# A change to a kernel

A Trainium2 kernel in raw Bass. Each change is traced through the code before it is run; then its result is given, and at the end why.

## The inputs

From the reference program:

~~~python
kernel_name = 'mk_vit_tower_d2_tok_img1024_r4_d8ce14'
~~~

The reference program's inputs, by name, type and shape:

~~~text
x: float32 [16, 3, 96, 96]
L0_tok_W_lin: float32 [256, 768]
L0_tok_b_lin: float32 [256]
L0_tok_class_token: float32 [1, 1, 256]
L0_tok_position_embeddings: float32 [1, 37, 256]
L0_attn_w_q: float32 [256, 1024]
L0_attn_w_k: float32 [256, 1024]
L0_attn_w_v: float32 [256, 1024]
L0_attn_w_o: float32 [1024, 256]
L0_attn_rel_bias_table: float32 [32, 16]
L0_ffn_router_w: float32 [7, 256]
L0_ffn_w_gate: float32 [7, 256, 1024]
L0_ffn_w_up: float32 [7, 256, 1024]
L0_ffn_w_down: float32 [7, 1024, 256]
L0_ffn_sw_gate: float32 [1, 256, 1024]
L0_ffn_sw_up: float32 [1, 256, 1024]
L0_ffn_sw_down: float32 [1, 1024, 256]
L1_attn_W_delta: float32 [256, 256]
L1_attn_b_delta: float32 [256]
L1_attn_W_value: float32 [256, 256]
L1_attn_b_value: float32 [256]
L1_ffn_W_r: float32 [256, 256]
L1_ffn_W_k: float32 [256, 256]
L1_ffn_W_v: float32 [256, 256]
L1_ffn_mu_r: float32 [256]
L1_ffn_mu_k: float32 [256]
~~~

## The kernel

This version passes the check below. Parts that the changes do not touch are left out, as marked.

~~~python
import math
from contextlib import ExitStack
import numpy as np
import concourse.bass as bass
from concourse import mybir
F32 = mybir.dt.float32
F32R = mybir.dt.float32r
ACT = mybir.ActivationFunctionType
ALU = mybir.AluOpType
AX = mybir.AxisListType
P = 128
B = 16
# ... lines 13 to 15 left out
T = NP + 1
N = B * T
D = 256
KD = D // P
# ... lines 20 to 26 left out
KH = HID // P
E = 7
NX = E + 1
C = 2
NC = N // C
BC = B // C
NPC = BC * NP
PAIRS = B // 2
PPC = PAIRS // C
NT = 640
TT = NT // P
# ... lines 38 to 60 left out
FRONT = 12
BACK = KH * C - FRONT
YROWS = E * SLOTS
def pat(a, off, *dims):
    return bass.AP(a.tensor, a.offset + off, [list(a.ap[0])] + [list(d) for d in dims])
def vit_tower(nc, patches, w_lin, par, const, table, w_q, w_k, w_v, w_o, w_gate, w_up, w_down, w_l1, out):
    ctx = ExitStack()
    with ctx:
# ... lines 69 to 74 left out
        hT = sb("hT", KD * N)
        xnf = sb("xn_f32", KD * NT)
# ... lines 77 to 91 left out
        small = sb("small", 24)
# ... lines 93 to 100 left out
        PW = KF * NPC * C
# ... lines 102 to 118 left out
        bh_h, bh_l = cr[:, r0:r0 + BACK * NC], cr[:, r0 + BACK * NC:r0 + 2 * BACK * NC]
        r0 += 2 * BACK * NC
# ... lines 121 to 123 left out
        XW = B * (T + 1)
# ... lines 125 to 148 left out
        tmp = [vreg[:, o:o + KD * N] for o in [L1W + k * KD * N for k in range(4)] + [0, KD * N]]
        silu_k, prod_k = ptb[:, 2 * NC:4 * NC], sreg[:, 4 * G:4 * G + 2 * NC]
        silu_b, prod_b, wprod_b = (sreg[:, k * 2 * NC:(k + 1) * 2 * NC] for k in range(3))
        route = sreg[:, 4 * G + 2 * NC:3072]
        ex, sel = route[:, 0:35], route[:, 265:305]
        bias_q = ptb[:, 0:HEADS * T]
        cbe = ptb[:, 0:N]
        ident = cb[:, CB_ID:CB_ID + P]
        XT = [(0, 4, 4, 0), (4, 8, 7, 0), (8, 10, 7, 0)]
        assert XT[-1][1] == TT * KD
        LG0, POS0, TOT0 = 0, 48, 88
        def route_bank(t):
            return 7 if t < TA else 6
        count_i = ctx.enter_context(nc.sbuf_tensor("count_i", [P, 1], mybir.dt.int32))
        row_i = ctx.enter_context(nc.sbuf_tensor("row_i", [P, 2 * TT], mybir.dt.uint32))
        s = {n: sem(n) for n in (
            "d_par d_const d_table d_l1 d_out "
            "const_set pad_set gap_set bias_mm bias_ev d_bias tok_hi tok_lo tok_mm cls_set h_ready "
            "ln_mean ln_xc ln_sq ln_var ln_log ln_rs ln_xn ln_hi ln_lo "
            "v_mm v_ev_act v_ev_dve q_mm k_mm q_ev k_ev sc_mm sc_ev maxed shifted expd summed recip normed "
            "pt_mm pt_ev ctx_mm ctx_hi ctx_lo wo_mm "
            "d_zero d_rows d_x1 d_x2 xt_mm xt_ok sel_set pos_mm count_set rows_set acc_ok acc1_ok "
            "g_mm g_silu g_mul g_hi g_lo xg_mm g_xh g_xl g_y y_ok r_scaled mixed spread_mm hot_ok slot_ok yw_hi yw_lo merged "
            "b_mm b_silu b_mul b_hi b_lo b_dn "
# ... lines 173 to 179 stand in the diff
        w_lo = [sem(f"w_lo{i}") for i in range(3)]
        HALVES = ("g0", "u0", "g1", "u1")
        PARTS = HALVES + ("dn",)
        d_e = {n: sem(f"d_{n}") for n in PARTS}
        hi_e = {n: sem(f"hi_{n}") for n in PARTS}
        lo_e = {n: sem(f"lo_{n}") for n in PARTS}
        d_y = [sem(f"d_y{i}") for i in range(2)]
        d_back = [sem(f"d_back{t}") for t in range(TT)]
        def bank(k, cols=512, off=0):
            return ps[:, k, off:off + cols]
        def chunk(a, c, width=N):
            return pat(a, c * NC, [width, KD], [1, NC])
        def piece(a, n, rows=KH):
            if n == "dn":
                return a[:, 2 * W1:2 * W1 + rows * D]
            return pat(a[:], (n[0] == "u") * W1 + int(n[1]) * (HID // 2), [HID, KD], [1, HID // 2])
        def tokens(t):
            return min(P, N - t * P)
        def unit(u):
            return (u // KH, u % KH) if u < KH else (1, u - KH + KH * C - FRONT if u < FRONT else u - FRONT)
        def image(half, j, b, a):
# ... lines 201 to 221 left out
        def _(sp):
            for i in range(3):
                for o, x, n in ((wlin_s, w_lin, KF * D // 3), (patch_s, patches, PW // 3)):
                    sp.dma_start(o[:, i * n:(i + 1) * n], x[:, i * n:(i + 1) * n]).then_inc(d_patch[i], 16)
            sp.dma_start(pb[:], par).then_inc(s["d_par"], 16)
            sp.dma_start(cb[:], const).then_inc(s["d_const"], 16)
            sp.dma_start(tb[0:BUCKETS, :], table).then_inc(s["d_table"], 16)
# ... lines 229 to 232 left out
            sp.dma_start(part(2).rearrange("p (k n) -> p k n", k=KD), rows(w_v, KD)).then_inc(d_w[2], 16)
            sp.dma_start(part(1).rearrange("p (k n) -> p k n", k=KD), rows(w_k, KD)).then_inc(d_w[1], 16)
            sp.dma_start(part(0).rearrange("p (k n) -> p k n", k=KD), rows(w_q, KD)).then_inc(d_w[0], 16)
            sp.wait_ge(w_lo[2], 1)
            sp.wait_ge(s["up_lo"], 1)
            sp.dma_start(part(2).rearrange("p (k n) -> p k n", k=HP), rows(w_o, HP)).then_inc(d_w[2], 16)
            sp.wait_ge(s["bias_ev"], 2)
            sp.wait_ge(s["gap_set"], 1)
            for b2 in range(2):
                sp.dma_start(bias[b2 * RT:b2 * RT + T, :], bias_q[0:T, :]).then_inc(s["d_bias"], 16)
            sp.dma_start(xrows[0:E * SLOTS, :].rearrange("(p r) n -> p (r n)", p=P).rearrange("p (a b) -> p a b", b=P),
                         pat(zero[:], 0, [0, E * SLOTS * D // P // P], [1, P])).then_inc(s["d_zero"], 16)
            sp.dma_start(yrows[YROWS - SLOTS:YROWS, :].rearrange("(p r) n -> p (r n)", p=P).rearrange("p (a b) -> p a b", b=P),
                         pat(zero[:], 0, [0, SLOTS * D // P // P], [1, P])).then_inc(s["d_zero"], 16)
            def load(n, e, rows=KH):
                x = e % NX
                if n == "dn":
                    sp.dma_start(piece(ws, n, rows).rearrange("p (k n) -> p k n", k=rows),
                                 w_down[x].rearrange("(k p) n -> p k n", p=P)[:, 0:rows, :]).then_inc(d_e[n], 16)
                else:
                    w, j = (w_gate if n[0] == "g" else w_up), int(n[1])
                    sp.dma_start(piece(ws, n),
                                 w[x].rearrange("(k p) n -> p k n", p=P)[:, :, j * (HID // 2):(j + 1) * (HID // 2)]
                                 ).then_inc(d_e[n], 16)
            def reload(n, e, rows=KH):
                sp.wait_ge(lo_e[n], e)
                load(n, e, rows)
            sp.wait_ge(w_lo[0], 1)
            sp.wait_ge(s["up_lo"], 3)
            load("g0", 0)
            sp.wait_ge(w_lo[1], 1)
            sp.wait_ge(s["up_lo"], 2)
            load("u0", 0)
            load("g1", 0)
            load("u1", 0)
            sp.wait_ge(w_lo[2], 2)
            load("dn", 0)
            for n in HALVES:
                reload(n, 1)
            reload("dn", 1)
            sp.wait_ge(s["d_rows"], 16 * 2 * TT)
            sp.dma_start(x_rows[:, 0:G].rearrange("p (s n) -> p s n", s=ST),
                         xrows[0:SLOTS, :].rearrange("(s p) n -> p s n", p=P)).then_inc(s["d_x1"], 16)
            sp.dma_start(x_rows[:, G:E * G].rearrange("p (s n) -> p s n", n=D),
                         xrows[SLOTS:E * SLOTS, :].rearrange("(s p) n -> p s n", p=P)).then_inc(s["d_x2"], 16)
            for n in HALVES:
                reload(n, 2)
            for e in range(2, E):
                reload("dn", e)
                for n in HALVES:
                    reload(n, e + 1)
            reload("dn", E)
            reload("g0", NX)
            reload("u0", NX)
            sp.wait_ge(s["xg_mm"], E - 1)
            sp.dma_start(l1_s, w_l1).then_inc(s["d_l1"], 16)
            reload("dn", NX, KH // 2)
            for c in range(C):
                sp.wait_ge(s["out_ok"], KD * (c + 1))
                sp.dma_start(out.rearrange("(m p) n -> p m n", p=P)[:, :, c * NC:(c + 1) * NC],
                             chunk(tmp[5], c)).then_inc(s["d_out"], 16)
            sp.wait_ge(s["d_out"], 16 * C)
        @block.gpsimd
        def _(pool):
            g = nc.gpsimd
            g.memset(ones[:], 1.0 / D).then_inc(s["const_set"], 1)
            g.memset(zero[:], 0.0).then_inc(s["const_set"], 1)
            g.memset(eps[:], EPS).then_inc(s["const_set"], 1)
            for a in (xnf, xh, xl):
                g.memset(pat(a[:], N, [NT, KD], [1, NT - N]).bitcast(F32), 0.0).then_inc(s["pad_set"], 1)
            g.memset(bias[0:QR, :], 0.0).then_inc(s["gap_set"], 1)
            g.memset(sreg[0:QR, 0:3 * SC], 0.0).then_inc(s["gap_set"], 1)
            def half_low(n, e):
                pool.wait_ge(hi_e[n], e + 1)
                g.tensor_tensor(piece(wl, n), piece(ws, n), piece(wh, n).bitcast(F32),
                                ALU.subtract).then_inc(lo_e[n], 1)
            def down_low(e, rows=KH):
                pool.wait_ge(hi_e["dn"], e + 1)
                g.tensor_tensor(piece(wl, "dn", rows), piece(ws, "dn", rows), piece(wh, "dn", rows).bitcast(F32),
                                ALU.subtract).then_inc(lo_e["dn"], 1)
            for p in (2, 1, 0):
                r = slice(p * W1 + W1 // 2, (p + 1) * W1)
                pool.wait_ge(w_hi[p], 2 if p == 2 else 1)
                if p == 0:
                    pool.wait_ge(s["ln_lo"], 1)
                g.tensor_tensor(wl[:, r], ws[:, r], wh[:, r].bitcast(F32), ALU.subtract).then_inc(s["up_lo"], 1)
            for t in range(2 * HP + 1):
# ... lines 320 to 324 left out
                if t >= 1:
# ... lines 326 to 328 left out
                    g.tensor_tensor(sc, sc, pat(stat[0:QR, :], (u % 3) * 24 + 16, [1, 8], [0, T]),
                                    ALU.mult).then_inc(s["normed"], 1)
# ... lines 331 to 373 left out
            with pool.Else():
                def dense_expert(e):
                    def weigh(u):
                        pool.wait_ge(s["gate_mul"], e * 16 + (u + 1 - BACK))
                        pool.wait_ge(s["hid_lo"], e * 16 + (u - 1 - BACK))
                        g.tensor_tensor(wprod_b[:, (u % 2) * NC:(u % 2 + 1) * NC],
                                        prod_b[:, (u % 2) * NC:(u % 2 + 1) * NC],
                                        cbe[:, (u // 8) * NC:(u // 8 + 1) * NC], ALU.mult).then_inc(s["weighted"], 1)
                    def low(u):
                        pool.wait_ge(s["hid_hi"], e * 16 + (u + 1 - BACK))
                        g.tensor_tensor(hid_l[:, (u % 4) * NC:(u % 4 + 1) * NC],
                                        wprod_b[:, (u % 2) * NC:(u % 2 + 1) * NC],
                                        hid_h[:, (u % 4) * NC:(u % 4 + 1) * NC].bitcast(F32),
                                        ALU.subtract).then_inc(s["hid_lo"], 1)
                    weigh(0)
                    for u in range(1, 16):
                        weigh(u)
                        low(u - 1)
                    low(15)
                for i in range(2):
                    g.memset(wprod_b[:, i * NC:(i + 1) * NC], 0.0).then_inc(s["weighted"], 1)
                pool.wait_ge(s["cb_ev"], 2 * E)
                pool.wait_ge(s["weighted"], 2)
                def weighted_expert(e):
                    g.tensor_copy(cbe, cbc[:, bass.ds((e - 1) * N, N)]).then_inc(s["cbe_set"], 1)
                    pool.wait_ge(s["cbe_set"], e)
                    dense_expert(e)
                weighted_expert(1)
                with pool.Fori(2, NX) as e:
                    half_low("u0", e)
                    half_low("u1", e)
                    weighted_expert(e)
# ... lines 406 to 411 stand in the diff
            def log_exp_tables():
                a.preload_act_table_set("natural_log_exp_and_others")
            log_exp_tables()
            def w_high(p, n):
                a.activation(wh[:, p * W1:p * W1 + n], ws[:, p * W1:p * W1 + n], ACT.Copy).then_inc(w_hi[p], 1)
            for i in range(3):
                act.wait_ge(d_patch[i], 32)
                for k in (2 * i, 2 * i + 1):
                    for o, x, n in ((wh, wlin_s, D), (patch_h, patch_s, B * NP)):
                        a.activation(o[:, k * n:(k + 1) * n], x[:, k * n:(k + 1) * n], ACT.Copy).then_inc(s["tok_hi"], 1)
            act.wait_ge(d_w[2], 16)
            for k in range(KD):
                r = slice(2 * W1 + k * INNER, 2 * W1 + (k + 1) * INNER)
                a.activation(wh[:, r], ws[:, r], ACT.Copy).then_inc(w_hi[2], 1)
            act.wait_ge(d_w[1], 16)
            w_high(1, W1)
            def preload(func, j):
                a.activation(small[:, 8 + j:9 + j], eps[:, 0:1], func)
            def square(L, c):
                act.wait_ge(s["ln_xc"], 2 * L + c + 1)
                a.activation(chunk(sq[:], c), chunk(xc[:], c), ACT.Square).then_inc(s["ln_sq"], 1)
            def root(L, c):
# ... lines 434 to 437 left out
                a.activation(r, r, ACT.Exp, scale=-0.5).then_inc(s["ln_rs"], 1)
            def high(L, c):
                act.wait_ge(s["ln_xn"], 2 * L + c + 1)
                a.activation(chunk(xh[:], c, NT), chunk(xnf[:], c, NT), ACT.Copy).then_inc(s["ln_hi"], 1)
# ... lines 442 to 454 left out
            def v_evac(pair):
                act.wait_ge(s["v_mm"], 2 * pair + 1)
                a.activation(v_half(pair, 0), ps[0:VR, v_bank(pair, 0), :], ACT.Copy).then_inc(s["v_ev_act"], 1)
            for pair in range(PPC):
                v_evac(pair)
            def q_evac(n):
# ... lines 461 to 464 left out
                a.activation(qb[:, (hp % 2) * NT + c * NC:(hp % 2) * NT + (c + 1) * NC], bank(qk_bank(n), NC),
                             ACT.Copy).then_inc(s["q_ev"], 1)
            def k_evac(n):
# ... lines 468 to 471 left out
                a.activation(kb[:, (hp % 2) * N + c * NC:(hp % 2) * N + (c + 1) * NC], bank(qk_bank(n) + 1, NC),
                             ACT.Copy).then_inc(s["k_ev"], 1)
# ... lines 474 to 476 left out
            for t in range(2 * HP + 2):
                if t >= 2:
# ... lines 479 to 482 left out
                    a.activation(pat(ptb[0:VR, :], (v % 2) * NC, [T, 8], [1, T]),
                                 pat(ps[0:VR, 2, :], 0, [RT, 8], [1, T]), ACT.Copy).then_inc(s["pt_ev"], 1)
# ... lines 485 to 496 left out
                if t >= 2:
                    act.wait_ge(s["ctx_mm"], v + 1)
                    hp, c = v // 2, v % 2
                    a.activation(context_of(ctx_h, hp, c), context_banks(), ACT.Copy).then_inc(s["ctx_hi"], 1)
            def piece_high(n, e, rows=KH):
                act.wait_ge(d_e[n], e * 16 + 16)
                a.activation(piece(wh, n, rows), piece(ws, n, rows), ACT.Copy).then_inc(hi_e[n], 1)
            def shared_down_high(i, done):
                h = slice(2 * W1 + i * W1 // 2, 2 * W1 + (i + 1) * W1 // 2)
                act.wait_ge(d_e["dn"], 16)
                a.activation(wh[:, h], ws[:, h], ACT.Copy).then_inc(done, 1)
# ... lines 508 to 515 left out
            def silu(e, u):
                done = 0 if isinstance(e, int) and e == 0 else e * 16 - BACK
# ... lines 518 to 522 left out
            def shared_high(u):
# ... lines 524 to 526 left out
                a.activation(hid_h[:, (u % 4) * NC:(u % 4 + 1) * NC], prod_b[:, (u % 2) * NC:(u % 2 + 1) * NC],
                             ACT.Copy).then_inc(s["hid_hi"], 1)
            def tokens_copy(i):
                n0, n1, b, o = XT[i]
                act.wait_ge(s["xt_mm"], i + 1)
                a.activation(xt_f[:, n0 * P:n1 * P], bank(b, (n1 - n0) * P, o), ACT.Copy).then_inc(s["xt_ok"], 1)
# ... lines 533 to 555 left out
            def rows_high(e):
                act.wait_ge(s["xg_mm"], e)
                src = bank(0) if e == 1 else pat(bank(4), SLOTS, [512, KD], [1, SLOTS])
                a.activation(xg(e)[0], src, ACT.Copy).then_inc(s["g_xh"], 1)
# ... lines 560 to 565 left out
            def last_high(*parts):
                act.wait_ge(s["d_l1"], 16)
                for i in parts:
                    r = slice(i * KD * D, (i + 1) * KD * D)
                    a.activation(last_part(i)[0], l1_s[:, r], ACT.Copy).then_inc(s["l1_hi"], 1)
# ... lines 571 to 574 left out
            def back_high(i):
                act.wait_ge(s["b_mul"], i + 1)
                a.activation(bh_h[:, i * NC:(i + 1) * NC], prod_k[:, (i % 2) * NC:(i % 2 + 1) * NC],
                             ACT.Copy).then_inc(s["b_hi"], 1)
            def scale_second(t):
                n = tokens(t)
                act.wait_ge(d_back[t], 32)
                a.activation(back1[0:n, t * D:(t + 1) * D], back1[0:n, t * D:(t + 1) * D], ACT.Copy,
                             scale=tok_w[0:n, TT + t:TT + t + 1]).then_inc(s["r_scaled"], 1)
            def back():
                back_silu(0)
                back_silu(1)
                for i in range(BACK):
                    back_high(i)
                    if i + 2 < BACK:
                        back_silu(i + 2)
            def dense_expert(e):
                def high(u):
                    act.wait_ge(s["weighted"], e * 16 + (u - 13))
                    act.wait_ge(s["dn_mm"], e * 16 + (u - 3 - BACK))
                    a.activation(hid_h[:, (u % 4) * NC:(u % 4 + 1) * NC], wprod_b[:, (u % 2) * NC:(u % 2 + 1) * NC],
                                 ACT.Copy).then_inc(s["hid_hi"], 1)
# ... lines 597 to 602 left out
            with act.If(act.value_load(count_i[0:1, 0:1]) <= SLOTS):
                def gathered_expert(e):
# ... lines 605 to 609 left out
                    def high(i):
                        act.wait_ge(s["g_mul"], x * 4 + (i + 1))
                        a.activation(gh_h[:, i * G:(i + 1) * G], prod_g[:, (i % 2) * G:(i % 2 + 1) * G],
                                     ACT.Copy).then_inc(s["g_hi"], 1)
# ... lines 614 to 636 left out
                    if final:
                        act.wait_ge(s["slot_ok"], 2)
                        for st in range(ST):
                            a.activation(yw_h[:, st * D:(st + 1) * D], bank(4 + st, D), ACT.Copy,
                                         scale=slot_w[:, st:st + 1]).then_inc(s["yw_hi"], 1)
# ... lines 642 to 646 left out
                    a.activation(y_s[:, o:o + D], bank(4, D), ACT.Copy).then_inc(s["y_ok"], 1)
# ... lines 648 to 665 left out
            with act.Else():
                def all_high(e):
                    act.wait_ge(s["gate_mul"], e * 16 - BACK)
                    for n in HALVES:
                        piece_high(n, e)
                    act.wait_ge(s["dn_mm"], e * 16 - BACK)
# ... lines 672 to 677 left out
                act.wait_ge(s["gate_mul"], NX * 16 - BACK)
                piece_high("g0", NX)
                piece_high("u0", NX)
                act.wait_ge(s["dn_mm"], NX * 16 - BACK)
                piece_high("dn", NX, KH // 2)
                back()
                last_high(*range(5))
            def sigmoid_tables():
                a.preload_act_table_set("sigmoid_and_others")
            log_exp_tables()
            square(2, 0)
            root(2, 0)
            high(2, 0)
            square(2, 1)
            root(2, 1)
            sigmoid_tables()
            high(2, 1)
            def deltas(c):
                for m in range(KD):
                    i = KD * c + m
                    act.wait_ge(s["ra_mm"], 2 * i + 1)
                    a.activation(tmp[0][:, m * N + c * NC:m * N + (c + 1) * NC], bank(4 + i, NC), ACT.Sigmoid,
                                 bias=pb[:, PB_BD + m:PB_BD + m + 1]).then_inc(s["ra_sig"], 1)
                for m in range(KD):
# ... lines 702 to 722 stand in the diff
                for m in range(KD):
                    i = KD * c + m
                    act.wait_ge(s["rk_mm"], 4 * c + 3 + m)
                    a.activation(tmp[0][:, m * N + c * NC:m * N + (c + 1) * NC], bank(4 + i, NC),
                                 ACT.Sigmoid).then_inc(s["r_sig"], 1)
            deltas(0)
            deltas(1)
            log_exp_tables()
# ... lines 731 to 749 stand in the diff
        def _(dve):
            v = nc.vector
            chain = [0]
            def link(ins):
                chain[0] += 1
                ins.then_inc(s["dve_chain"], 1)
                dve.wait_ge(s["dve_chain"], chain[0])
            def sub(o, x, hi):
                return v.tensor_tensor(o, x, hi.bitcast(F32), ALU.subtract)
            def w_low(p, n):
                return sub(wl[:, p * W1:p * W1 + n], ws[:, p * W1:p * W1 + n],
                           wh[:, p * W1:p * W1 + n]).then_inc(w_lo[p], 1)
            for k in range(KF):
                for j, (o, x, h, n) in enumerate(((wl, wlin_s, wh, D), (patch_l, patch_s, patch_h, B * NP))):
                    r = slice(k * n, (k + 1) * n)
                    dve.wait_ge(s["tok_hi"], 2 * k + j + 1)
                    sub(o[:, r], x[:, r], h[:, r]).then_inc(s["tok_lo"], 1)
            dve.wait_ge(s["d_par"], 16)
            link(v.tensor_tensor(small[:, 0:KD], pb[:, PB_CLS:PB_CLS + KD],
                                 pat(pb[:], PB_POS, [T, KD]), ALU.add))
            v.tensor_copy(pat(hT[:], 0, [N, KD], [T, B]),
                          pat(small[:], 0, [1, KD], [0, B])).then_inc(s["cls_set"], 1)
            for i, (m, c) in enumerate(MC):
                dve.wait_ge(s["tok_mm"], i + 1)
                v.scalar_tensor_tensor(out=pat(hT[:], m * N + c * NC + 1, [T, BC], [1, NP]),
                                       in0=bank(4 + i, NPC).rearrange("p (b n) -> p b n", b=BC),
                                       scalar=pb[:, PB_BLIN + m:PB_BLIN + m + 1],
                                       in1=pat(pb[:], PB_POS + m * T + 1, [0, BC], [1, NP]),
                                       op0=ALU.add, op1=ALU.add).then_inc(s["h_ready"], 1)
            def centre(L, c):
                dve.wait_ge(s["ln_mean"], 2 * L + c + 1)
                v.tensor_tensor(chunk(xc[:], c), chunk(hT[:], c), pat(mean_bank(L, c), 0, [0, KD], [1, NC]),
                                ALU.subtract).then_inc(s["ln_xc"], 1)
            def normal(L, c):
                dve.wait_ge(s["ln_rs"], 2 * L + c + 1)
                v.tensor_tensor(chunk(xnf[:], c, NT), chunk(xc[:], c), pat(rstd[:], c * NC, [0, KD], [1, NC]),
                                ALU.mult).then_inc(s["ln_xn"], 1)
            def low(L, c):
                dve.wait_ge(s["ln_hi"], 2 * L + c + 1)
                sub(chunk(xl[:], c, NT), chunk(xnf[:], c, NT), chunk(xh[:], c, NT)).then_inc(s["ln_lo"], 1)
            def norm(L):
# ... lines 791 to 794 left out
                for c in range(C):
# ... lines 796 to 817 left out
            for t in range(2 * HP + 3):
                if t < 2 * HP:
# ... lines 820 to 823 left out
                    v.tensor_tensor(pat(sreg[0:QR, :], (t % 3) * SC, [4 * T2, 2], [T2, 4], [1, T]),
                                    pat(ps[0:QR, 0, :], 0, [512, 2], [T, 4], [1, T]),
                                    pat(bias[0:QR, :], 2 * hp * T, [T, 2], [0, 4], [1, T]),
                                    ALU.add).then_inc(s["sc_ev"], 1)
# ... lines 828 to 835 left out
                if 1 <= t <= 2 * HP:
# ... lines 837 to 839 left out
                    v.tensor_reduce(sm, tiles8(u), AX.X, ALU.add).then_inc(s["summed"], 1)
# ... lines 841 to 848 left out
            def add_attention(i):
# ... lines 850 to 852 left out
                v.tensor_tensor(hT[:, r], hT[:, r], bank(6 - 2 * c + m, NC), ALU.add).then_inc(s["h_ready"], 1)
# ... lines 854 to 875 left out
            def take_logits(i, t0, t1):
                dve.wait_ge(s["rt_mm"], i)
                link(v.tensor_copy(lg[:, t0 * 8:t1 * 8], bank(route_bank(t0), (t1 - t0) * 8, LG0 + t0 * 8)))
            def rank_experts(t0, t1):
# ... lines 880 to 883 left out
                link(v.tensor_tensor(pat(gt, 0, *three), pat(lg, t0 * 8, *jj), pat(lg, t0 * 8, *ee), ALU.is_gt))
                link(v.tensor_tensor(pat(eq, 0, *three), pat(lg, t0 * 8, *jj), pat(lg, t0 * 8, *ee), ALU.is_equal))
                link(v.tensor_tensor(pat(eq, 0, *three), pat(eq, 0, *three),
                                     pat(cb[:], CB_TRI, [0, n], [E, E], [1, E]), ALU.mult))
                link(v.tensor_tensor(gt[:, 0:n * 49], gt[:, 0:n * 49], eq[:, 0:n * 49], ALU.add))
                link(v.tensor_reduce(rank[:, r], pat(gt, 0, [E, n * E], [1, E]), AX.X, ALU.add))
                link(v.tensor_scalar(selm[:, r], rank[:, r], 1.5, None, ALU.is_lt))
                v.tensor_tensor(pat(sel, t0 * 8, [8, n], [1, E]), pat(selm, t0 * E, [E, n], [1, E]),
                                pat(rcb, RB_REAL + t0, [1, n], [0, E]), ALU.mult).then_inc(s["sel_set"], 1)
            def shift_logits():
                link(v.tensor_reduce(mx5, pat(lg, 0, [8, TT], [1, E]), AX.X, ALU.max))
                v.tensor_tensor(pat(ex, 0, [E, TT], [1, E]), pat(lg, 0, [8, TT], [1, E]),
                                pat(mx5, 0, [1, TT], [0, E]), ALU.subtract).then_inc(s["rt_shift"], 1)
            def token_weights():
                dve.wait_ge(s["rt_exp"], 1)
                link(v.tensor_tensor(ex, ex, selm, ALU.mult))
                link(v.tensor_reduce(sm5, pat(ex, 0, [E, TT], [1, E]), AX.X, ALU.add))
                link(v.reciprocal(sm5, sm5))
                v.memset(pat(comb, E, [8, TT]), 1.0).then_inc(s["comb_set"], 1)
                v.tensor_tensor(pat(comb, 0, [8, TT], [1, E]), pat(ex, 0, [E, TT], [1, E]),
                                pat(sm5, 0, [1, TT], [0, E]), ALU.mult).then_inc(s["comb_set"], 1)
            def rows(i, t0, t1):
# ... lines 906 to 909 left out
                link(v.tensor_copy(pat(tot, 1 + t0, [1, n], [TT + 1, E]),
                                   pat(bank(route_bank(t0)), TOT0 + t0 * 8, [8, n], [1, E])))
                link(v.tensor_tensor_scan(first, rcb[:, RB_KEEP:RB_SLOT], tot, 0.0, ALU.mult, ALU.add))
                link(v.tensor_tensor(pat(rowb, t0 * E, [E, n], [1, E]),
                                     pat(bank(route_bank(t0)), POS0 + t0 * 8, [8, n], [1, E]),
                                     pat(first, t0, [1, n], [TT + 1, E]), ALU.add))
                for k in range(2):
                    w = v.scalar_tensor_tensor(out=pick[:, k * 35 + t0 * E:k * 35 + t1 * E], in0=rank[:, r],
                                               scalar=float(k), in1=rowb[:, r], op0=ALU.is_equal, op1=ALU.mult)
                link(w)
                for k in range(2):
                    w = v.tensor_reduce(row_f[:, k * TT + t0:k * TT + t1],
                                        pat(pick, k * 35 + t0 * E, [E, n], [1, E]), AX.X, ALU.add)
                link(w)
                v.tensor_copy(pat(row_i[:], t0, [TT, 2], [1, n]),
                              pat(row_f, t0, [TT, 2], [1, n])).then_inc(s["rows_set"], 1)
                if t1 == TT:
                    link(v.tensor_tensor(held, pat(first, TT, [TT + 1, E]), pat(tot, 0, [TT + 1, E]), ALU.subtract))
                    link(v.tensor_reduce(count, held, AX.X, ALU.max))
                    v.tensor_copy(count_i[:], count).then_inc(s["count_set"], 1)
            def late_rows():
                link(v.tensor_scalar(place, pat(rowb, E - 1, [E, TT]), float(1 - (E - 1) * SLOTS), None, ALU.add))
                link(v.tensor_tensor(place, place, pat(selm, E - 1, [E, TT]), ALU.mult))
                link(v.tensor_scalar(place, place, -1.0, None, ALU.add))
            def choice_weights():
                for k in range(2):
                    w = v.scalar_tensor_tensor(out=pat(pick, k * 35, [E, TT], [1, E]), in0=pat(rank, 0, [E, TT], [1, E]),
                                               scalar=float(k), in1=pat(comb, 0, [8, TT], [1, E]),
                                               op0=ALU.is_equal, op1=ALU.mult)
                link(w)
                v.tensor_reduce(tok_w, pat(pick, 0, [E, 2 * TT], [1, E]), AX.X, ALU.add)
            def add_shared(i, done):
                m, c = MC[i]
                r = slice(m * N + c * NC, m * N + (c + 1) * NC)
                v.tensor_tensor(hT[:, r], hT[:, r], bank(4 + i, NC), ALU.add).then_inc(done, 1)
# ... lines 945 to 947 left out
            for u in range(FRONT):
# ... lines 949 to 953 left out
                v.tensor_tensor(prod_b[:, r], silu_b[:, r], bank(2 * (u % 2) + 1, NC),
                                ALU.mult).then_inc(s["gate_mul"], 1)
# ... lines 956 to 991 left out
            def back_mul(i):
# ... lines 993 to 997 left out
                v.tensor_tensor(prod_k[:, r], silu_k[:, r], bank(2 * (i % 2) + 1, NC), ALU.mult).then_inc(s["b_mul"], 1)
# ... lines 999 to 1002 left out
            def weigh(t):
# ... lines 1004 to 1006 left out
                v.scalar_tensor_tensor(out=back0[0:n, o:o + D], in0=back0[0:n, o:o + D],
                                       scalar=tok_w[0:n, t:t + 1], in1=back1[0:n, o:o + D],
                                       op0=ALU.mult, op1=ALU.add).then_inc(s["mixed"], 1)
            def back():
                back_mul(0)
                back_mul(1)
                for i in range(BACK):
                    back_low(i)
                    if i + 2 < BACK:
# ... lines 1016 to 1019 left out
            def dense_expert(e):
                for u in range(16):
                    dve.wait_ge(s["silu_ok"], e * 16 + (u + 1 - BACK))
                    dve.wait_ge(s["weighted"], e * 16 + (u - 15))
                    r = slice((u % 2) * NC, (u % 2 + 1) * NC)
                    v.tensor_tensor(prod_b[:, r], silu_b[:, r], bank(2 * (u % 2) + 1, NC),
                                    ALU.mult).then_inc(s["gate_mul"], 1)
            link(v.tensor_scalar(small[:, 4:8], pb[:, PB_MUR:PB_MUR + 4], -1.0, 1.0, ALU.mult, ALU.add))
            linked = chain[0]
            with dve.If(dve.value_load(count_i[0:1, 0:1]) <= SLOTS):
# ... lines 1030 to 1036 left out
                def spread_weights():
                    dve.wait_ge(s["spread_mm"], 2)
                    dve.wait_ge(s["hot_ok"], 1)
                    for st in range(ST):
                        for b, at, c, n0, n1 in SPREAD:
                            w = v.tensor_tensor(sq[:, st * N + c * NC + n0:st * N + c * NC + n1],
                                                hot(st, c, n0, n1).bitcast(F32), bank(b, n1 - n0, at), ALU.mult)
                    w.then_inc(s["slot_ok"], 1)
                    dve.wait_ge(s["slot_ok"], 1)
                def gathered_expert(e):
                    x, final = e - 1, e == E
                    def gate(i):
                        dve.wait_ge(s["g_silu"], x * 4 + (i + 1))
                        v.tensor_tensor(pat(prod_g, (i % 2) * G, [SLOTS, 2], [1, SLOTS]),
                                        pat(silu_g, (i % 2) * G, [SLOTS, 2], [1, SLOTS]),
                                        pat(bank(2 * (i % 2)), SLOTS, [512, 2], [1, SLOTS]),
                                        ALU.mult).then_inc(s["g_mul"], 1)
# ... lines 1054 to 1078 left out
                    if final:
                        v.tensor_reduce(slot_w, pat(sq[:], 0, [N, ST], [1, N]), AX.X, ALU.add).then_inc(s["slot_ok"], 1)
# ... lines 1081 to 1086 left out
                    if final:
                        dve.wait_ge(s["slot_ok"], 2)
                        for st in range(ST):
                            dve.wait_ge(s["yw_hi"], st + 1)
                            r = slice(st * D, (st + 1) * D)
                            v.scalar_tensor_tensor(out=yw_l[:, r], in0=bank(4 + st, D), scalar=slot_w[:, st:st + 1],
                                                   in1=yw_h[:, r].bitcast(F32), op0=ALU.mult,
# ... lines 1094 to 1105 left out
                def add_merged(m, c):
                    r = slice(m * N + c * NC, m * N + (c + 1) * NC)
                    v.tensor_tensor(hT[:, r], hT[:, r], bank(4 + 2 * c + m, NC), ALU.add).then_inc(s["h_ready"], 1)
# ... lines 1109 to 1126 left out
                dve.wait_ge(s["b_dn"], BACK)
# ... lines 1128 to 1131 left out
            with dve.Else():
# ... lines 1133 to 1161 left out
                dve.wait_ge(s["b_dn"], BACK)
# ... lines 1163 to 1168 left out
            def inject(c):
                for m in range(KD):
                    i = KD * c + m
                    r = slice(m * N + c * NC, m * N + (c + 1) * NC)
                    dve.wait_ge(s["ra_sig"], 4 * c + m + 1)
                    dve.wait_ge(s["ra_mm"], 2 * i + 2)
                    w = v.scalar_tensor_tensor(out=tmp[1][:, r], in0=bank(i, NC),
                                               scalar=pb[:, PB_BV + m:PB_BV + m + 1],
                                               in1=tmp[0][:, r], op0=ALU.add, op1=ALU.mult)
                dve.wait_ge(s["ra_sig"], 4 * c + 4)
                return v.memset(pat(tmp[2], c * NC, [N, KD], [T, BC]), 0.0)
            def states(c):
                for m in range(KD):
                    r = slice(m * N + c * NC, m * N + (c + 1) * NC)
                    w = v.tensor_tensor_scan(tmp[3][:, r], tmp[2][:, r], tmp[1][:, r], 0.0, ALU.mult, ALU.add)
                return w
            def add_states(c):
                for m in range(KD):
                    r = slice(m * N + c * NC, m * N + (c + 1) * NC)
                    v.tensor_tensor(hT[:, r], hT[:, r], tmp[3][:, r], ALU.add).then_inc(s["h_ready"], 1)
            def normal_spread(c):
                dve.wait_ge(s["ln_rs"], 7 + c)
                for m in range(KD):
# ... lines 1192 to 1202 stand in the diff
                                           in1=pat(tmp[(4, 1)[k]], m * N + c * NC, [T, BC], [1, T]),
                                           op0=ALU.mult, op1=ALU.add).then_inc(s["mix_ok"], 1)
            def mix_low(c, k, highs):
                dve.wait_ge(s["mix_hi"], highs)
                sub(chunk((xl[:, 0:KD * N], xk_l)[k], c), chunk(tmp[2 + k], c),
                    chunk((xh[:, 0:KD * N], xk_h)[k], c)).then_inc(s["mix_lo"], 1)
            def relu_square(c):
                dve.wait_ge(s["k_relu"], c + 1)
                v.tensor_tensor(chunk(tmp[4], c), chunk(tmp[1], c), chunk(tmp[1], c), ALU.mult).then_inc(s["k_sq"], 1)
            def relu_low(c):
                dve.wait_ge(s["k_sq"], c + 1)
                dve.wait_ge(s["k_hi"], c + 1)
                sub(chunk(xk_l, c), chunk(tmp[4], c), chunk(xk_h, c)).then_inc(s["k_lo"], 1)
            link(inject(0))
            v.memset(pat(xnf[:], 0, [T + 1, KD * B]), 0.0)
            link(states(0))
            add_states(0)
            link(inject(1))
            centre(3, 0)
            link(states(1))
# ... lines 1223 to 1247 stand in the diff
            def three(o, a_h, a_l, b_h, b_l, start, stop):
                mm(o, a_h, b_h, start=start, stop=False)
                mm(o, a_h, b_l, start=False, stop=False)
                return mm(o, a_l, b_h, start=False, stop=stop)
            def keep_clock(n, b=3):
                for _ in range(n):
                    mm(bank(b, P), zero[:], zero[:], start=True, stop=True)
            pe.wait_ge(s["const_set"], 3)
            keep_clock(15)
            for k in range(KF):
                pe.wait_ge(s["tok_lo"], 2 * k + 2)
                for i, (m, c) in enumerate(MC):
                    w_ = slice(k * D + m * P, k * D + (m + 1) * P)
                    x_ = slice(k * NP * B + c * NPC, k * NP * B + (c + 1) * NPC)
                    w = three(bank(4 + i, NPC), wh[:, w_], wl[:, w_], patch_h[:, x_], patch_l[:, x_],
                              k == 0, k == KF - 1)
                    if k == KF - 1:
                        w.then_inc(s["tok_mm"], 1)
            def mean(L, c):
                pe.wait_ge(s["h_ready"], 4 * L + 2 * c + 2)
                for k in range(KD):
                    w = mm(mean_bank(L, c), ones[:], hT[:, k * N + c * NC:k * N + (c + 1) * NC],
# ... lines 1270 to 1322 left out
            for c in range(C):
# ... lines 1324 to 1401 left out
            def gate_up(e, u):
                shared = isinstance(e, int) and e == 0
                c, j = unit(u) if shared else (u // KH, u % KH)
                if not (shared and u < 2):
                    pe.wait_ge(s["gate_mul"], u - 1 if shared else e * 16 + (u - 1 - BACK))
# ... lines 1407 to 1413 left out
            def down(e, u, first=False):
                shared = isinstance(e, int) and e == 0
                c, j = unit(u) if shared else (u // KH, u % KH)
                pe.wait_ge(s["hid_lo"], u + 1 if shared else e * 16 + (u + 1 - BACK))
# ... lines 1418 to 1423 left out
            def logits(t0, t1, normed):
                pe.wait_ge(s["ln_xn"], normed)
                for t in range(t0, t1):
                    for k in range(KD):
                        w = mm(bank(route_bank(t), E, LG0 + t * 8), xnf[:, k * NT + t * P:k * NT + (t + 1) * P],
                               pb[:, PB_WR + k * E:PB_WR + (k + 1) * E], start=(k == 0), stop=(k == KD - 1))
                w.then_inc(s["rt_mm"], 1)
            def turn_tokens(i):
# ... lines 1432 to 1436 left out
                for n in range(n0, n1):
                    t, k = n // KD, n % KD
                    w = nc.tensor.transpose(bank(b, P, o + (n - n0) * P),
                                            xnf[:, k * NT + t * P:k * NT + (t + 1) * P], ident)
# ... lines 1441 to 1496 left out
            def back_gate_up(i):
                if i >= 2:
                    pe.wait_ge(s["b_mul"], i - 1)
# ... lines 1500 to 1506 left out
            def back_down(j):
# ... lines 1508 to 1510 left out
                for m in range(KD):
                    w_ = slice(2 * W1 + j * D + m * P, 2 * W1 + j * D + (m + 1) * P)
                    x_ = slice(j * NC, (j + 1) * NC)
                    w = three(bank(6 + m, NC), wh[:, w_], wl[:, w_], bh_h[:, x_], bh_l[:, x_],
                              False, j == BACK - 1)
                w.then_inc(s["b_dn"], 1)
            def back():
                for i in range(BACK + 2):
                    if i < BACK:
# ... lines 1520 to 1624 left out
                back_down(3)
            with pe.Else():
                pe.wait_ge(s["gate_mul"], FRONT)
                pe.wait_ge(s["acc_ok"], 2)
                pe.wait_ge(s["comb_set"], 2)
                pe.wait_ge(s["g_xl"], 1)
                for i in range(KD):
                    mm(bank(4 + i, NC), zero[:], xnf[:, 0:NC], start=True, stop=False)
                for e in range(E):
                    if e >= 2:
                        pe.wait_ge(s["cb_ev"], 2 * (e - 1))
                    for t in range(TT):
                        w = mm(ps[:, 2 * (e % 2) + t // 4, (t % 4) * P:(t % 4 + 1) * P],
                               pat(comb, t * 8 + e, [0, P]), ident, start=True, stop=True)
                    w.then_inc(s["cb_mm"], 1)
                pe.wait_ge(s["cb_ev"], 2 * E)
                with pe.Fori(1, NX) as e:
                    dense_expert(e)
                for i in range(KD):
                    mm(bank(4 + i, P), zero[:], ident, start=False, stop=True).then_inc(s["moe_mm"], 1)
                half_ready(0, NX)
                pe.wait_ge(s["gate_mul"], NX * 16 - BACK)
# ... lines 1647 to 1654 stand in the diff
            pe.wait_ge(s["l1_lo"], 5)
            for i, (m, c) in enumerate(MC):
                pe.wait_ge(s["ln_lo"], 5 + c)
                for w_i, b in ((0, 4 + i), (1, i)):
                    for k in range(KD):
                        x_ = slice(k * NT + c * NC, k * NT + (c + 1) * NC)
                        w = three(bank(b, NC), *last(w_i, k, m),
# ... lines 1662 to 1674 stand in the diff
                    b = KD * c + m + (4 if w_i == 2 else 0)
                    for k in range(KD):
                        x_ = slice(k * N + c * NC, k * N + (c + 1) * NC)
                        w = three(bank(b, NC), *last(w_i, k, m),
# ... lines 1679 to 1685 stand in the diff
            for i, (m, c) in enumerate(MC):
                pe.wait_ge(s["r_sig"], i + 1)
                pe.wait_ge(s["k_lo"], c + 1)
                for k in range(KD):
                    x_ = slice(k * N + c * NC, k * N + (c + 1) * NC)
                    w = three(bank(4 + i, NC), *last(4, k, m),
                              xk_h[:, x_], xk_l[:, x_], k == 0, k == KD - 1)
                w.then_inc(s["vv_mm"], 1)
def bucket_onehot():
    rp = 36 - np.arange(100)
    half, exact = BUCKETS // 2, BUCKETS // 4
    a = np.abs(rp)
    far = exact + (np.log(np.maximum(a, 1).astype(np.float32) / np.float32(exact))
                   / np.float32(math.log(128 / exact)) * np.float32(half - exact)).astype(np.int32)
    bucket = (rp > 0) * half + np.where(a < exact, a, np.minimum(far, half - 1))
    oh = np.zeros((P, 100), np.float32)
    for j in range(73):
        oh[bucket[j], j] = 1.0
    return oh
def routing_constants():
    p, f, t = np.arange(P), np.float32, np.arange(TT + 1)[None, :]
    return np.concatenate([
# ... lines 1708 to 1749 left out
~~~

## The check

Each version is built for the chip and then run in the instruction-level simulator with its race detector on. The run must end, and the outputs must be finite and agree with the reference within bounds. A version can fail by a data race, a semaphore race, a deadlock, NaN or inf, wrong values, a read of memory that it has not written, or a refusal by the build. The simulator fills memory that was never written with NaN and refuses most reads of bytes that still belong to an earlier tile.

## Change 1, to the kernel above

~~~diff
--- before.py
+++ after.py
@@ -173,7 +173,7 @@
             "rt_mm rt_shift rt_exp dve_chain comb_set cb_mm cb_ev "
             "up_lo dn0_hi dn0_lo gu_mm silu_ok gate_mul "
             "weighted cbe_set hid_hi hid_lo dn_mm moe_mm l1_hi l1_lo ra_mm ra_sig "
-            "mix_mul mix_ok mix_hi mix_lo rk_mm r_sig k_relu k_sq k_hi k_lo vv_mm out_ok").split()}
+            "mix_mul mixr_mul mix_ok mix_hi mix_lo rk_mm r_sig k_relu k_sq k_hi k_lo vv_mm gated out_ok").split()}
         d_patch = [sem(f"d_patch{i}") for i in range(3)]
         d_w = [sem(f"d_w{i}") for i in range(3)]
         w_hi = [sem(f"w_hi{i}") for i in range(3)]
@@ -406,6 +406,16 @@
                 g.memset(small[:, 16:17], 0.0).then_inc(s["xg_mm"], E - 1)
                 half_low("u0", NX)
                 down_low(NX, KH // 2)
+            for c in range(C):
+                pool.wait_ge(s["ln_xn"], 8 + 2 * c)
+                for m in range(KD):
+                    g.tensor_scalar(pat(tmp[4], m * N + c * NC, [T, BC], [1, T]),
+                                    pat(xnf[:], m * XW + c * BC * (T + 1), [T + 1, BC], [1, T]),
+                                    small[:, 4 + m:5 + m], None, ALU.mult).then_inc(s["mixr_mul"], 1)
+            for m in range(KD):
+                r = slice(m * N, m * N + NC)
+                pool.wait_ge(s["gated"], m + 1)
+                g.tensor_tensor(tmp[5][:, r], hT[:, r], tmp[2][:, r], ALU.add).then_inc(s["out_ok"], 1)
         @block.scalar
         def _(act):
             a = nc.scalar
@@ -702,21 +712,21 @@
                     r = slice(m * N + c * NC, m * N + (c + 1) * NC)
                     act.wait_ge(s["ra_sig"], 4 * c + m + 1)
                     a.activation(tmp[2][:, r], tmp[0][:, r], ACT.Copy, scale=-1.0, bias=1.0).then_inc(s["ra_sig"], 1)
-            def previous(c, k):
+            def previous(c):
                 act.wait_ge(s["ln_xn"], 8 + 2 * c)
                 for m in range(KD):
-                    j = 2 * k + m
-                    a.activation(pat(tmp[(4, 1)[k]], m * N + c * NC, [T, BC], [1, T]),
+                    a.activation(pat(tmp[1], m * N + c * NC, [T, BC], [1, T]),
                                  pat(xnf[:], m * XW + c * BC * (T + 1), [T + 1, BC], [1, T]),
-                                 ACT.Copy, scale=small[:, 4 + j:5 + j]).then_inc(s["mix_mul"], 1)
+                                 ACT.Copy, scale=small[:, 6 + m:7 + m]).then_inc(s["mix_mul"], 1)
             def mix_high(c, k, mixed):
                 act.wait_ge(s["mix_ok"], mixed)
                 a.activation(chunk((xh[:, 0:KD * N], xk_h)[k], c), chunk(tmp[2 + k], c),
                              ACT.Copy).then_inc(s["mix_hi"], 1)
-            def relu_high(c):
+            def relu_first(c):
                 act.wait_ge(s["rk_mm"], 4 * c + 2)
                 a.activation(chunk(tmp[1], c), pat(bank(2 * c), 0, [512, KD], [1, NC]),
                              ACT.Relu).then_inc(s["k_relu"], 1)
+            def relu_high(c):
                 act.wait_ge(s["k_relu"], c + 1)
                 a.activation(chunk(xk_h, c), chunk(tmp[1], c), ACT.Square).then_inc(s["k_hi"], 1)
             def receptance(c):
@@ -731,19 +741,19 @@
             square(3, 0)
             root(3, 0)
             act.wait_ge(s["l1_lo"], 5)
-            previous(0, 1)
+            previous(0)
             square(3, 1)
             mix_high(0, 1, 2)
             root(3, 1)
-            previous(0, 0)
-            previous(1, 1)
             mix_high(0, 0, 4)
+            previous(1)
+            relu_first(0)
             mix_high(1, 1, 6)
-            previous(1, 0)
+            relu_high(0)
+            mix_high(1, 0, 8)
             sigmoid_tables()
-            mix_high(1, 0, 8)
-            relu_high(0)
             receptance(0)
+            relu_first(1)
             relu_high(1)
             receptance(1)
         @block.vector
@@ -1192,11 +1202,11 @@
                     v.tensor_tensor(pat(xnf[:], m * XW + c * BC * (T + 1) + 1, [T + 1, BC], [1, T]),
                                     pat(xc[:], m * N + c * NC, [T, BC], [1, T]),
                                     pat(rstd[:], c * NC, [T, BC], [1, T]), ALU.mult).then_inc(s["ln_xn"], 1)
-            def mix(c, k, multiplied):
+            def mix(c, k):
                 dve.wait_ge(s["ln_xn"], 8 + 2 * c)
                 for m in range(KD):
                     j = 2 * k + m
-                    dve.wait_ge(s["mix_mul"], multiplied + m + 1)
+                    dve.wait_ge(s["mix_mul"] if k else s["mixr_mul"], 2 * c + m + 1)
                     v.scalar_tensor_tensor(out=pat(tmp[2 + k], m * N + c * NC, [T, BC], [1, T]),
                                            in0=pat(xnf[:], m * XW + c * BC * (T + 1) + 1, [T + 1, BC], [1, T]),
                                            scalar=pb[:, PB_MUR + j:PB_MUR + j + 1],
@@ -1223,25 +1233,29 @@
             add_states(1)
             normal_spread(0)
             centre(3, 1)
-            mix(0, 1, 0)
+            mix(0, 1)
+            mix(0, 0)
             mix_low(0, 1, 1)
             normal_spread(1)
-            mix(0, 0, 2)
-            mix(1, 1, 4)
             mix_low(0, 0, 2)
+            mix(1, 1)
+            mix(1, 0)
             mix_low(1, 1, 3)
-            mix(1, 0, 6)
             relu_square(0)
+            relu_low(0)
             mix_low(1, 0, 4)
-            relu_low(0)
             relu_square(1)
             relu_low(1)
             for i, (m, c) in enumerate(MC):
                 r = slice(m * N + c * NC, m * N + (c + 1) * NC)
                 dve.wait_ge(s["r_sig"], i + 1)
                 dve.wait_ge(s["vv_mm"], i + 1)
-                link(v.tensor_tensor(tmp[2][:, r], tmp[0][:, r], bank(4 + i, NC), ALU.mult))
-                v.tensor_tensor(tmp[5][:, r], hT[:, r], tmp[2][:, r], ALU.add).then_inc(s["out_ok"], 1)
+                w = v.tensor_tensor(tmp[2][:, r], tmp[0][:, r], bank(4 + i, NC), ALU.mult)
+                if c == 0:
+                    w.then_inc(s["gated"], 1)
+                else:
+                    link(w)
+                    v.tensor_tensor(tmp[5][:, r], hT[:, r], tmp[2][:, r], ALU.add).then_inc(s["out_ok"], 1)
         @block.tensor
         def _(pe):
             mm = nc.tensor.matmul
@@ -1647,8 +1661,10 @@
                 back()
                 mean(2, 0)
                 variance(2, 0)
+            pe.wait_ge(s["b_mul"], BACK)
+            keep_clock(4)
             mean(2, 1)
-            pe.wait_ge(s["b_mul"], BACK)
+            keep_clock(7)
             def last(w, k, m):
                 return [x[:, k * D + m * P:k * D + (m + 1) * P] for x in last_part(w)]
             variance(2, 1)
@@ -1662,13 +1678,12 @@
                                   xh[:, x_], xl[:, x_], k == 0, k == KD - 1)
                     w.then_inc(s["ra_mm"], 1)
             mean(3, 0)
-            keep_clock(4, 1)
+            keep_clock(6, 1)
             variance(3, 0)
-            keep_clock(3, 1)
             mean(3, 1)
-            keep_clock(6, 1)
+            keep_clock(8, 1)
             variance(3, 1)
-            keep_clock(3, 1)
+            keep_clock(2, 1)
             def project(c, w_i, a_h, a_l, low):
                 pe.wait_ge(s["mix_lo"], low)
                 for m in range(KD):
@@ -1679,7 +1694,6 @@
                                   a_h[:, x_], a_l[:, x_], k == 0, k == KD - 1)
                     w.then_inc(s["rk_mm"], 1)
             project(0, 3, xk_h, xk_l, 1)
-            keep_clock(8)
             project(0, 2, xh, xl, 2)
             project(1, 3, xk_h, xk_l, 3)
             project(1, 2, xh, xl, 4)
~~~

### Trace

1. Hunks in order.
- Semaphores `mixr_mul` and `gated` are added.
- Pool gains, after its If/Else, four `tensor_scalar` writes of `tmp[4]` and two adds into `tmp[5]` that increment `out_ok`.
- ACT: `previous` keeps only the k=1 half (`tmp[1]`), `relu_high` is split in two, and the call order changes.
- DVE: `mix` drops its count argument and waits on two semaphores; calls are reordered; the final loop writes `tmp[5]` only for c=1, and c=0 increments `gated`.
- PE: the `b_mul` wait moves before `mean(2, 1)`; `keep_clock` calls on banks 3 and 1 are added, resized or dropped.

2. Pool scaling: are its inputs ready? It waits `ln_xn` at 8+2c. Norms 0 to 2 give 6 and `normal_spread` gives one per m, so 8 means chunk 0 is complete and 10 means chunk 1. The pad memset of `xnf` precedes `link(states(0))` on DVE. `small[:, 4:8]` was written in a linked instruction before the If. Both precede `ln_xn` 8. The operands are SBUF, with a [P,1] scalar, and no PSUM is involved, so Pool may execute it.

3. Does Pool overwrite live bytes of `tmp[4]`? It starts at `vreg` offset 0, below L1W. The layout lines are left out, but ACT's `act.wait_ge(s["l1_lo"], 5)` hints that `l1_s` staging may lie there. Pool lacks that wait. However, PE has `pe.wait_ge(s["l1_lo"], 5)` before any `ra_mm`, `inject` waits for `ra_mm`, and `normal_spread(0)` follows it. Thus `ln_xn` 8 implies `l1_lo` 5; the PE wait closes it.

4. `mix` counts. `previous(0)` brings `mix_mul` to 1, 2 and `previous(1)` to 3, 4; Pool does the same for `mixr_mul`. The wait `2 * c + m + 1` asks 1, 2 for c=0 and 3, 4 for c=1, and each semaphore has one incrementing engine. `mix_ok` becomes 2 after mix(0,1), 4 after mix(0,0), 6 after mix(1,1), 8 after mix(1,0). ACT's calls ask 2, 4, 6, 8 for exactly those. `mix_hi` 1..4 follows the same sequence as `mix_low`'s arguments, and so do PE's projects. These agree.

5. Can the new order deadlock? ACT: previous(0) needs `ln_xn` 8; square(3,1) needs centre(3,1), already issued; mix_high(0,1) needs mix(0,1); root(3,1) needs variance(3,1), which PE reaches before any project. DVE: mix(0,0) needs Pool's first two scalings; mix_low(0,1) needs `mix_hi` 1; normal_spread(1) needs `ln_rs` 8. ACT then does previous(1) with `ln_xn` 10, and relu_first(0) with `rk_mm` 2, from project(0,3) after `mix_lo` 1. mix_high(1,1) needs `mix_ok` 6, and DVE gets there without relu results. relu_high(0) precedes mix_high(1,0); DVE's relu_low(0) needs `k_hi` 1, and mix(1,0) is already issued. receptance(0) asks `rk_mm` 3, 4, and relu_first(1) asks 6. No cycle.

6. Overwrites within `tmp[1]`, `tmp[4]`, `xk_h`. relu_first(0) writes `tmp[1]` chunk 0 after `rk_mm` 2, which depends on mix_low(0,1), issued after mix(0,1) read it. relu_square(0) writes `tmp[4]` chunk 0 after `k_relu` 1, which follows `rk_mm` 2 and so mix_low(0,1), issued after mix(0,0) read it; Pool's later write is chunk 1, disjoint. relu_high(0) writes `xk_h` chunk 0 after project(0,3) and mix_low(0,1) finished, through `rk_mm` 2. relu_low(0) waits `k_sq` and `k_hi`. `previous(1)` follows states(1) through `ln_xn` 10. Nothing open here.

7. ACT tables: relu_first(0) and relu_high(0) now run before `sigmoid_tables()`. The Trainium skill's ScalarE page lists relu as filler in every set, and `Square` already runs under the exp/log set in `square(L, c)`.

8. `keep_clock` banks. Bank 1 was already written after mean(3,0), variance(3,0), mean(3,1) and variance(3,1); more or fewer repeats touch nothing new. Bank 3 is new around mean(2,1). `back_mul` reads banks 1 and 3, and `b_mul` at BACK closes that. Whether `mean_bank(2, 1)` or the variance bank of L=2 is 3 stands in left-out lines, so that stays undecided. Moving the `b_mul` wait earlier holds nothing up on printed evidence: `back_down(3)` or `back()` precedes it, and those need the last back products.

9. The final loop. MC goes (0,0), (1,0), (0,1), (1,1), since `4 + i` matches `KD * c + m`. For i=0, 1 DVE writes `tmp[2]` and raises `gated` to 1, 2; Pool waits m+1 and reads that slice, so the data is ordered. `hT` chunk 0 was finished by add_states(0), which `h_ready` and the later norm chain cover.

10. Who increments `out_ok`? Pool: `g.tensor_tensor(tmp[5][:, r], hT[:, r], tmp[2][:, r], ALU.add).then_inc(s["out_ok"], 1)` twice for c=0. DVE: the same increment twice for c=1. SP waits `sp.wait_ge(s["out_ok"], KD * (c + 1))`, that is 2, then 4. Value 2 must mean both Pool adds. Does anything hold DVE's i=2 add until Pool is done? DVE waits `r_sig` 3, `vv_mm` 3 and its own chain. `r_sig` comes from ACT after `rk_mm`; `vv_mm` from PE after `r_sig` and `k_lo`. None of these depends on Pool's adds, and DVE does not wait for `out_ok`.

11. Follow it: Pool m=0 gives 1; with Pool's m=1 add in flight, DVE i=2 may give 2. SP then starts the DMA of `chunk(tmp[5], 0)`, both m slices, while Pool may still be writing m=1. DVE could also supply both counts itself. Before the change all four increments came in order from DVE; that guarantee is gone. The wait at 4 is sound because all four increments are needed.

12. Weighing: `out_ok` at 2 can be met by increments of two unordered engines on the printed lines, whatever the timing. The associated output DMA race is a consequence of that same wait. The bank 3 question is only possible and rests on unseen lines. The forecast is a semaphore race at `out_ok`.

Verdict before the run: it fails with a semaphore race (chance of passing: 5 in 100).

### Result

The version failed with a semaphore race.

~~~text
SemaphoreRace: SP (I-165) waits for semaphore $218 out_ok >= 2, which can be met by Pool (I-624) (incremented it to 1), Pool (I-626) (incremented it to 2) and also by Pool (I-624) (incremented it to 1), DVE (I-2700) (incremented it to 3): on hardware the wait may pass after either.
~~~

## Trying a fix

Steps 10 to 12 found this: SP's `out_ok >= 2` is met by Pool I-624 and I-626, or by Pool I-624 and DVE I-2700. The two chunks need separate counts. `gated`, raised only by DVE, can carry chunk 1 without stalling DVE.

~~~diff
--- before.py
+++ after.py
@@ -289,5 +289,5 @@
             reload("dn", NX, KH // 2)
             for c in range(C):
-                sp.wait_ge(s["out_ok"], KD * (c + 1))
+                sp.wait_ge((s["out_ok"], s["gated"])[c], KD * (c + 1))
                 sp.dma_start(out.rearrange("(m p) n -> p m n", p=P)[:, :, c * NC:(c + 1) * NC],
                              chunk(tmp[5], c)).then_inc(s["d_out"], 16)
@@ -1256,5 +1256,5 @@
                 else:
                     link(w)
-                    v.tensor_tensor(tmp[5][:, r], hT[:, r], tmp[2][:, r], ALU.add).then_inc(s["out_ok"], 1)
+                    v.tensor_tensor(tmp[5][:, r], hT[:, r], tmp[2][:, r], ALU.add).then_inc(s["gated"], 1)
         @block.tensor
         def _(pe):
~~~

`out_ok` reaches 2 only through Pool's two adds. `gated` goes 1, 2 for chunk 0's products and 3, 4 for chunk 1's finished adds, all from DVE in order, so SP's wait at 4 covers both slices. Pool's waits at 1 and 2 keep their meaning. No semaphore is added. The remaining risk is a second fault hidden so far, chiefly the bank 3 writes around `mean(2, 1)`, which rest on left-out lines. Chance of passing: 88 in 100.

The patched version passed the check.

The run confirms that separate counts for the two chunks end the refusal; the patched version was not run on a chip. It cures the fault and adds no wait, so DVE's chunk 1 adds can still overlap Pool's. It gives up one meaning for `gated`, which now counts products at 1 and 2 and finished adds at 3 and 4. That numbering takes chunk 0 first in `MC`, whose definition is left out.

## Why change 1 failed

A wait for at least a count races when an increment that it did not count is ordered neither after the wait nor after the increments that it counted, and can stand in for one of them. Here the counted increments are Pool's two, and nothing orders DVE's first chunk 1 increment after them or after SP's wait, so it can stand in for Pool's second. Before the change all four increments came from DVE in order, which made 2 mean chunk 0.

On a chip SP could start sending chunk 0 before Pool's m = 1 slice is written. The Trainium skill's architecture page says the engines run in parallel and synchronize only through semaphores, so harm is possible. How often the timing allows it is not run.

The trace in hindsight. The forecast was right. Steps 10 and 11 decided it, and they hold: two increments from Pool, two from DVE, and an SP wait that a mix can meet. The counts recompute: `mix_mul` and `mixr_mul` at 1 to 4, `mix_ok` at 2, 4, 6, 8, `out_ok` waits at 2 and 4. Step 9 inferred the order of `MC`. Step 8 left open whether a mean or variance bank of the third norm is bank 3. The patched version passed with those `keep_clock` calls unchanged, which settles this for the check only; on a chip it is not run.

To carry over. When part of a loop's work moves to another engine, list every engine that increments the old semaphore, and test each wait on it for an increment that it does not count and that is ordered neither after the wait nor after the increments that it counts.
